# A change to a kernel

A Trainium2 kernel in raw Bass. Each change is traced through the code before it is run; then its result is given, and at the end why.

## The inputs

From the reference program:

~~~python
kernel_name = 'mk_adj_resnorm_d2_adj_r2_edbdba'
_drawn_inputs = setup_inputs
def setup_inputs(seed: int=0):
    np.random.seed(seed)
    _w = jnp.asarray
    def _rec_inputs():
        import jax
        import jax.numpy as jnp
        _gk = jax.random.key(seed)
        x = -0.0005207 + 1.001 * jax.random.normal(jax.random.fold_in(_gk, 1), (8192, 128), jnp.float32)
        _a = jax.random.bernoulli(jax.random.fold_in(_gk, 2), 0.000488281, (8192, 8192))
        _a = jnp.logical_or(_a, jnp.swapaxes(_a, -1, -2))
        _a = jnp.logical_or(_a, jnp.eye(8192, dtype=bool))
        adj = _a.astype(jnp.int32)
        return (x, adj)
    x, adj = _rec_inputs()
    def _L0_gnn_setup():
        import jax, jax.numpy as jnp
        import numpy as np
        ALPHA = 0.2
        MASK_VAL = -9000000000000000.0
        key = jax.random.key(seed)
        k1, k2, k3, k4 = jax.random.split(key, 4)
        N, Fin, Fout = (4096, 128, 128)
        h = jax.random.normal(k1, (N, Fin), dtype=jnp.float32)
        adj = jax.random.randint(k2, (N, N), 0, 2, dtype=jnp.int32)
        W = jax.random.normal(k3, (Fin, Fout), dtype=jnp.float32) * 0.06
        a = jax.random.normal(k4, (2 * Fout, 1), dtype=jnp.float32) * 0.06
        return {'h': h, 'adj': adj, 'W': W, 'a': a}
    _L0_gnn_all = _L0_gnn_setup()
    _L0_gnn_in = {k: v for k, v in _L0_gnn_all.items() if k in ('W', 'a')}
    del _L0_gnn_all
    def _L1_gnn_setup():
        import jax, jax.numpy as jnp
        import numpy as np
        N = 8192
        F_IN = 128
        F_OUT = 128
        key = jax.random.key(seed)
        k1, k2, k3 = jax.random.split(key, 3)
        x = jax.random.normal(k1, (N, F_IN), dtype=jnp.float32)
        adj = jax.random.randint(k2, (N, N), 0, 2, dtype=jnp.int32)
        stdv = np.sqrt(6.0 / (2 * F_IN + F_OUT)).astype(np.float32)
        weight = jax.random.uniform(k3, (2 * F_IN, F_OUT), dtype=jnp.float32, minval=-stdv, maxval=stdv)
        bias = jnp.zeros((F_OUT,), dtype=jnp.float32)
        return {'x': x, 'adj': adj, 'weight': weight, 'bias': bias}
    _L1_gnn_all = _L1_gnn_setup()
    _L1_gnn_in = {k: v for k, v in _L1_gnn_all.items() if k in ('weight', 'bias')}
    del _L1_gnn_all
    return {'x': x, 'adj': adj, 'L0_gnn_W': _L0_gnn_in['W'], 'L0_gnn_a': _L0_gnn_in['a'], 'L1_gnn_weight': _L1_gnn_in['weight'], 'L1_gnn_bias': _L1_gnn_in['bias']}
def setup_inputs(seed=0):
    import zlib
    import numpy as np
    out = dict(_drawn_inputs(seed))
    spreads = {'L1_gnn_bias': (0.0, 0.1)}
    factors = {}
    for name, (base, spread) in spreads.items():
        noise = np.random.default_rng([zlib.crc32(name.encode()), seed]).standard_normal(out[name].shape)
        drawn = base * np.exp(spread * noise) if base else spread * noise
        out[name] = jnp.asarray(drawn.astype(out[name].dtype))
    for name, factor in factors.items():
        out[name] = (out[name] * factor).astype(out[name].dtype)
    return out
~~~

## The kernel

This version passes the check below. Parts that the changes do not touch are left out, as marked.

~~~python
from contextlib import ExitStack
import concourse.bass as bass
from concourse import mybir
ALU = mybir.AluOpType
ACT = mybir.ActivationFunctionType
AX = mybir.AxisListType
F32 = mybir.dt.float32
BF16 = mybir.dt.bfloat16
F16 = mybir.dt.float16
F8 = mybir.dt.float8e4
U16 = mybir.dt.uint16
I32 = mybir.dt.int32
P = 128
BITS = 16
WPT = P // BITS
TPG = 2
GROUP = TPG * P
WPG = TPG * WPT
UNIT = 16
HALF = 8
MASK_SLOTS = 4
BIG = 2.0 ** 80
X_SCALE = 2.0 ** 11
E_SCALE = 2.0 ** 14
F8_ONE = 2.0 ** -9
WIDEST = 10.0
MASKED = 9e15
ADJ_SLOTS = 2
RING_1 = 4
EPS = 1e-5
ALPHA = 0.2
def adj_resnorm_kernel(nc, x, adj, w0, a0, w1, b1, consts, out):
    N, F = x.shape
    NG = N // GROUP
    NJ = N // P
    UPG = NJ // UNIT
    FD = F + 1
    ROW = 2 * FD
    XB = 4
    NX = NJ // XB
    X_SLOTS = 4
    COLS = UNIT * P
    WPU = UNIT * WPG
    s_dram = nc.dram_tensor("s_and_t", [2 * NJ, P], F32, kind="Internal").ap()
    wh_dram = nc.dram_tensor("wh_rows", [N, F], F32, kind="Internal").ap()
    x1_dram = nc.dram_tensor("x1_rows", [N, F], F32, kind="Internal").ap()
    parts_dram = nc.dram_tensor("x1_parts", [N, ROW], F16, kind="Internal").ap()
    ctx = ExitStack()
    with ctx:
        def sb(name, shape, dt):
            return ctx.enter_context(nc.sbuf_tensor(name, shape, dt))
        def sem(name):
            return ctx.enter_context(nc.semaphore(name))
        words = sb("words", [P, NG, NJ * WPG], U16)
        factors = sb("factors", [P, 2, NJ, ROW], F16)
        adj_ring = sb("adj_ring", [P, ADJ_SLOTS, TPG, COLS], I32)
        neg_ring = sb("neg_ring", [P, 2, UNIT, GROUP], BF16)
        pos_ring = sb("pos_ring", [P, MASK_SLOTS, HALF, GROUP], BF16)
        consts_sb = sb("consts_sb", [P, P + WPT], F32)
# ... lines 60 to 91 left out
        early = words[:, 2:NG // 2, :].rearrange("p g w -> p (g w)").bitcast(F32)
        sizes, at, early_of = dict(product=3 * UNIT * F, wq=F + 2, w_turn=P, a_sb=2,
                                   s_turn=P, sum_xb=P), 0, {}
        for name, size in sizes.items():
# ... lines 96 to 102 left out
        ring_1 = adj_ring[:, :, :, :].rearrange("p s t c -> p (s t c)").bitcast(BF16)\
            .rearrange("p (s j r) -> p s j r", s=RING_1, j=UNIT)
        turned = pos_ring[:, 0, :, :].rearrange("p j r -> p (j r)").bitcast(F32)[:, 0:2 * TPG * P]
        acc = [ctx.enter_context(nc.psum_tensor(f"acc{k}", [P, 512], F32)) for k in range(2 * TPG)]
        pack_ps = [ctx.enter_context(nc.psum_tensor(f"pack_ps{k}", [P, 512], F32)) for k in range(2)]
        turn_ps = [ctx.enter_context(nc.psum_tensor(f"turn_ps{k}", [P, 512], F32)) for k in range(2)]
        consts_in, w0_in, a0_in, w1_in, bias_in = (sem(n) for n in "consts_in w0_in a0_in w1_in bias_in".split())
        x_in_sem = [sem(f"x_in{k}") for k in range(X_SLOTS)]
        adj_in = [sem("adj_in0"), sem("adj_in1")]
        s_row_in = [sem("s_row_in0"), sem("s_row_in1")]
        rows_in, rows1_in = sem("rows_in"), sem("rows1_in")
        parts_in = [sem(f"parts_in{k}") for k in range(NJ // HALF)]
        s_out, x1_out, parts_out, y_out = (sem(n) for n in "s_out x1_out parts_out y_out".split())
        pack_w_ok, ones_ok, half_ok, tail_ok = (sem(n) for n in "pack_w_ok ones_ok half_ok tail_ok".split())
        w0_turned, w_turn_ok, wa_made, wa_ok = (sem(n) for n in "w0_turned w_turn_ok wa_made wa_ok".split())
# ... lines 118 to 132 left out
        (low_ok, spread_ok, wide_ok, wh_saved, wh_out, w_t_in, w_wh_in, w_adj_in, w_x_in, w_stored, w_parts_in, w_step,
         w_max, w_exp, w_turned, w_copied, w_sum, w_hidden, w_elu_in, w_elu, w_y, w_stats, w_mv, w_var, w_rstd, w_x1, w_high,
         w_low, w_masks) = (sem(n) for n in (
            "low_ok spread_ok wide_ok wh_saved wh_out w_t_in w_wh_in w_adj_in w_x_in w_stored w_parts_in w_step "
            "w_max w_exp w_turned w_copied w_sum w_hidden w_elu_in w_elu w_y w_stats w_mv w_var w_rstd w_x1 w_high "
            "w_low w_masks").split())
        mask1_ok, mask1_used, acc1_done, copied1, nd1_ok, inv1_ok, mean1_ok, turned1, turned1_ok, proj1_ok, xb1_ok = (
            sem(n) for n in ("mask1_ok mask1_used acc1_done copied1 nd1_ok inv1_ok mean1_ok turned1 turned1_ok "
                             "proj1_ok xb1_ok").split())
        y1_ok, stats1_ok, mv1_ok, var1_ok, rstd1_ok, out_ok = (
# ... lines 143 to 162 left out
        HC = N // 2
        def is_wide(eng):
            eng.wait_ge(wide_ok, 1)
            return eng.value_load(wide_flag[0:1, 0:1], min_val=0, max_val=1)
        block = ctx.enter_context(nc.Block())
        @block.sync
        def _(sp):
            def load_adj(g, c):
                sp.wait_ge(packed, UPG * g + c + 1)
                for t in range(TPG):
                    sp.dma_start(adj_ring[:, c % ADJ_SLOTS, t, :],
                                 adj_tiles[g, t, :, :, c * COLS:(c + 1) * COLS])\
                        .then_inc(adj_in[c % ADJ_SLOTS], 16)
            def load_s(g, slot):
                sp.dma_start(s_row[:, slot, :], s_rows[g, :].partition_broadcast(P)).then_inc(s_row_in[slot], 16)
            def store_x1(g):
                sp.wait_ge(x1_ok, TPG * (g + 1))
                sp.dma_start(x1_rows[g], rows_y[:, :, :]).then_inc(x1_out, 16)
                sp.wait_ge(low_part, g + 1)
                sp.dma_start(parts_rows[g], parts[:, :, :]).then_inc(parts_out, 16)
            def load_x(g, first=False):
                if not first:
                    sp.wait_ge(y_ok, g)
                sp.dma_start(rows_x[:, :, :], x_rows[g]).then_inc(rows_in, 16)
# ... lines 187 to 192 left out
            load_adj(0, 0)
            with sp.Fori(1, NX // X_SLOTS) as n:
                for k in range(X_SLOTS):
                    sp.wait_ge(x_turned, X_SLOTS * (n - 1) + k + 1)
# ... lines 197 to 200 left out
            sp.dma_start(w1_sb[:, :, :], w1.rearrange("(k f) o -> f k o", k=2)).then_inc(w1_in, 16)
            sp.dma_start(bias_row[:, :], b1.partition_broadcast(P)).then_inc(bias_in, 16)
            sp.wait_ge(s_turn_ok, 1)
            sp.dma_start(s_dram, s_turn).then_inc(s_out, 16)
# ... lines 205 to 209 left out
            wide = is_wide(sp)
            with sp.If(wide > 0):
                sp.dma_start(wh_dram.rearrange("(j p) f -> p j f", p=P), wh).then_inc(wh_out, 16)
                sp.wait_ge(wh_out, 16)
            sp.sem_inc(wh_saved, 1)
            def group(g, slot, first=False, adj_next=True, s_next=True):
                if adj_next:
                    for c in range(UPG):
                        load_adj(g + 1, c)
                if not first:
                    store_x1(g - 1)
                    load_x(g)
                if s_next:
                    sp.wait_ge(score_ok, 8 * (g + 1))
                    load_s(g + 2, slot)
            group(0, 0, first=True)
            with sp.Fori(0, NG // 2 - 2) as n:
                group(2 * n + 1, 1)
                group(2 * n + 2, 0)
            group(NG - 3, 1)
            group(NG - 2, 0, s_next=False)
            GPH = HALF // TPG
            for k in range(NJ // HALF):
# ... lines 233 to 239 left out
                sp.dma_start(factors[:, 0, HALF * k:HALF * (k + 1), :], parts_tiles[:, HALF * k:HALF * (k + 1), :])\
                    .then_inc(parts_in[k], 16)
            sp.wait_ge(x1_out, 16 * NG)
            def wide_loads(i):
                sp.wait_ge(w_max, i + 1)
                sp.dma_start(adj_all, adj_rows[i]).then_inc(w_adj_in, 16)
                sp.wait_ge(w_y, i + 1)
                sp.dma_start(rows_x[:, 0, :], x_tile[i]).then_inc(w_x_in, 16)
            with sp.If(wide > 0):
                for k in range(NJ // HALF):
                    sp.wait_ge(parts_in[k], 16)
# ... lines 251 to 255 left out
                sp.dma_start(wh_all, wh_dram.rearrange("(j p) f -> p j f", p=P)).then_inc(w_wh_in, 16)
                with sp.Fori(0, NJ) as i:
                    wide_loads(i)
                    sp.wait_ge(w_x1, i + 1)
# ... lines 260 to 264 left out
            def rows_1(g):
                sp.dma_start(rows_x[:, :, :], x1_rows[g]).then_inc(rows1_in, 16)
            def store_1(g):
                sp.wait_ge(out_ok, TPG * (g + 1))
                sp.dma_start(out_rows[g], rows_y[:, :, :]).then_inc(y_out, 16)
            rows_1(0)
            with sp.Fori(1, NG) as g:
                sp.wait_ge(turned1, g)
                sp.wait_ge(xb1_ok, g)
# ... lines 274 to 278 left out
        def _(pool):
# ... lines 280 to 285 left out
            def make_product(n):
                c, k = n // 2, n % 2
                js = slice(c * UNIT, (c + 1) * UNIT)
                if n >= 3:
                    pool.wait_ge((e_low_ok, f_low_ok)[(n - 3) % 2], (n - 3) // 2 + 1)
                pool.tensor_tensor(product[:, n % 3, :, :], wh[:, js, :],
                                   (e_col, f_col)[k][:, js].unsqueeze(2).to_broadcast([P, UNIT, F]), ALU.mult)\
                    .then_inc(product_ok, 1)
            def low_of_f(c):
                js = slice(c * UNIT, (c + 1) * UNIT)
                pool.wait_ge(high_ok, 2 * c + 2)
                pool.tensor_tensor(factors[:, 1, js, FD:FD + F], product[:, (2 * c + 1) % 3, :, :],
                                   factors[:, 1, js, 0:F], ALU.subtract).then_inc(f_low_ok, 1)
            pool.wait_ge(ef_ok, 2)
            make_product(0)
# ... lines 301 to 305 left out
            def inverse_deviation(n, mv_sem, var_sem, rstd_sem):
                pool.wait_ge(half_ok, 1)
                pool.wait_ge(mv_sem, n)
                pool.tensor_scalar(var_eps, mv[:, :, 1], EPS, None, ALU.add).then_inc(var_sem, TPG)
                pool.wait_ge(var_sem, n)
                pool.tensor_tensor(rstd, var_eps, minus_half, ALU.pow).then_inc(rstd_sem, TPG)
            def softmax_rows(g):
# ... lines 313 to 332 left out
                pool.tensor_scalar(hidden, hidden, 0.0, -1.0, ALU.max, ALU.add).then_inc(relu_ok, 1)
            def elu_and_residual(g, first=False):
                pool.wait_ge(relu_ok, g + 1)
                pool.wait_ge(exp_ok, g + 1)
                pool.tensor_tensor(hidden, hidden, exp_in, ALU.add).then_inc(elu_ok, 1)
                pool.wait_ge(elu_ok, g + 1)
                pool.wait_ge(rows_in, 16 * (g + 1))
                if not first:
                    pool.wait_ge(x1_out, 16 * g)
                pool.tensor_tensor(rows_y[:, :, :], hidden, rows_x[:, :, :], ALU.add).then_inc(y_ok, 1)
            def output_0(g, first=False):
                softmax_rows(g)
                elu_and_residual(g, first)
# ... lines 346 to 357 left out
            output_0(0, first=True)
            with pool.Fori(1, NG) as g:
                output_0(g)
            with pool.If(is_wide(pool) > 0):
                with pool.Fori(TPG, TPG * NJ + 1, TPG) as n:
                    inverse_deviation(n, w_mv, w_var, w_rstd)
            with pool.Fori(TPG, TPG * NG + 1, TPG) as n:
                inverse_deviation(n, mv1_ok, var1_ok, rstd1_ok)
        @block.scalar
        def _(act):
# ... lines 368 to 372 left out
            act.activation(wq[:, F:F + 2], turn_ps[1][:, 0:2], ACT.Copy).then_inc(wa_ok, 1)
            def copy_turned(n, first=False):
                for k in range(2):
                    act.wait_ge(x_turned, 2 * n + k + 1)
                    if not first:
                        act.wait_ge(wh_made, 2 * n + k - 1)
                    act.activation(x_t[:, k, :], turn_ps[k][:, :], ACT.Copy,
                                   accum_out=x_sums[:, bass.ds(2 * n + k, 1)]).then_inc(x_t_ok, 1)
            def copy_words(g, c):
                act.wait_ge(packed, UPG * g + c + 1 + ADJ_SLOTS)
                act.activation(words[:, g, c * WPU:(c + 1) * WPU], pack_ps[c % 2][:, 0:WPU], ACT.Copy)\
                    .then_inc(words_ok, 1)
            copy_turned(0, True)
            with act.Fori(1, NX // 2) as n:
                copy_turned(n)
            act.wait_ge(s_turned, 1)
# ... lines 389 to 398 left out
            def scores(g, slot, h):
                act.wait_ge(mask_used, 8 * g + h + 1)
                for j in range(HALF):
                    a = act.activation(pos_ring[:, h % MASK_SLOTS, j, :], s_row[:, slot, :], ACT.Relu,
                                       bias=t_big[:, h * HALF + j:h * HALF + j + 1], scale=BIG)
                a.then_inc(score_ok, 1)
            def copy_positive(g, first=False):
                if not first:
                    act.wait_ge(elu_ok, g)
                for b in range(TPG):
                    act.wait_ge(acc_done, 3 * g + 2 * b + 1)
                    act.activation(part_sums[:, b, :], acc[2 * b][:, 0:ROW], ACT.Copy,
                                   scale=u_col[:, bass.ds(TPG * g + b, 1)]).then_inc(pos_copied, 1)
            def exponential(g):
                act.wait_ge(exp_in_ok, g + 1)
                act.activation(exp_in, exp_in, ACT.Exp).then_inc(exp_ok, 1)
            def high_parts(g, first=False):
                act.wait_ge(x1_ok, TPG * (g + 1))
                if first:
                    act.wait_ge(tail_ok, 2)
                else:
                    act.wait_ge(parts_out, 16 * g)
                act.activation(parts[:, :, 0:F], rows_y[:, :, :], ACT.Copy, scale=X_SCALE).then_inc(high_part, 1)
            def next_words(g, c, last=False):
                if not (last and c >= 2):
                    copy_words(g + c // 2, (c + 2) % UPG)
            def normalise(g, first=False):
                act.wait_ge(shift_ok, TPG * (g + 1))
                if not first:
                    act.wait_ge(low_part, g)
                for b in range(TPG):
                    act.activation(rows_y[:, b, :], rows_y[:, b, :], ACT.Identity, bias=shift[:, b:b + 1],
                                   scale=rstd[:, b:b + 1]).then_inc(x1_ok, 1)
            def group(g, slot, loads, second=False, last=False):
                act.wait_ge(s_row_in[slot], 16 * loads)
                for h in range(8):
# ... lines 435 to 442 left out
                        copy_positive(g - 1, second)
                    if h == 4:
                        exponential(g - 1)
                    if h == 6:
                        normalise(g - 1, second)
                    if h == 7:
                        high_parts(g - 1, second)
            act.wait_ge(s_row_in[0], 16)
            for c in range(UPG):
                for h in (2 * c, 2 * c + 1):
                    scores(0, 0, h)
                for k in range(2):
                    act.wait_ge(product_ok, 2 * c + k + 1)
                    act.activation(factors[:, k, c * UNIT:(c + 1) * UNIT, 0:F], product[:, (2 * c + k) % 3, :, :],
                                   ACT.Copy)\
                        .then_inc(high_ok, 1)
                next_words(0, c)
            group(1, 1, 1, second=True)
            with act.Fori(1, NG // 2 - 1) as n:
                group(2 * n, 0, n + 1)
                group(2 * n + 1, 1, n + 1)
            group(NG - 2, 0, NG // 2)
            group(NG - 1, 1, NG // 2, last=True)
            copy_positive(NG - 1)
            exponential(NG - 1)
            normalise(NG - 1)
            high_parts(NG - 1)
            with act.If(is_wide(act) > 0):
                with act.Fori(0, NJ) as i:
                    act.wait_ge(w_max, i + 2)
                    for k in range(2):
                        act.activation(prob[k], prob[k], ACT.Exp, bias=neg_max, accum_out=half_sum[:, k:k + 1])\
                            .then_inc(w_exp, 1)
                    for q in range(NX):
                        act.wait_ge(w_turned, NX * i + q + 1)
                        act.wait_ge(w_sum, NX * i + q + 1)
                        act.activation(prob_t[q % 2], turn_ps[q % 2][:, :], ACT.Copy).then_inc(w_copied, 1)
                    act.wait_ge(w_elu_in, i + 1)
                    act.activation(mean_row[:, 0:F], mean_row[:, 0:F], ACT.Exp).then_inc(w_elu, 1)
                    act.wait_ge(w_x1, i + 1)
                    act.activation(parts[:, 0, 0:F], rows_y[:, 0, :], ACT.Copy, scale=X_SCALE).then_inc(w_high, 1)
            def copy_sums(g, banks=(0, 1), ahead=0, first=False):
                if first:
                    act.wait_ge(elu_ok, NG)
                else:
                    act.wait_ge(nd1_ok, g)
                act.wait_ge(acc1_done, g + 1)
                act.activation(part_sums[:, 0, :], acc[banks[0]][:, 0:ROW], ACT.Copy).then_inc(copied1, 1)
                act.wait_ge(mask1_used, UPG * (g + 1) + RING_1 + ahead)
                act.activation(part_sums[:, 1, :], acc[banks[1]][:, 0:ROW], ACT.Copy).then_inc(copied1, 1)
            def copy_turned_1(g, first=False):
                act.wait_ge(turned1, g + 1)
                if not first:
                    act.wait_ge(proj1_ok, g)
                act.activation(turned, turn_ps[0][:, :], ACT.Copy).then_inc(turned1_ok, 1)
            copy_sums(0, ahead=UPG - 1, first=True)
            copy_turned_1(0, True)
            copy_sums(1, banks=(2, 3))
            copy_turned_1(1)
            with act.Fori(2, NG) as g:
                copy_sums(g)
                copy_turned_1(g)
        @block.tensor
        def _(pe):
            pe.sem_inc(mask_used, MASK_SLOTS)
            pe.sem_inc(mask1_used, RING_1)
            pe.wait_ge(consts_in, 16)
            pe.wait_ge(w0_in, 16)
            pe.transpose(turn_ps[0][:, 0:P], wq[:, 0:F], ident).then_inc(w0_turned, 1)
            pe.wait_ge(w_turn_ok, 1)
            pe.wait_ge(a0_in, 16)
            pe.matmul(turn_ps[1][:, 0:2], w_turn, a_sb, start=True, stop=True).then_inc(wa_made, 1)
            pe.wait_ge(wa_ok, 1)
            pe.wait_ge(ones_ok, 1)
            def turn_x(n, k, first=False):
                pe.wait_ge(x_in_sem[k], 16 * (n + 1))
                if not first:
                    pe.wait_ge(x_t_ok, X_SLOTS * n + k - 1)
                for j in range(XB):
                    m = pe.transpose(turn_ps[k % 2][:, j * P:(j + 1) * P], x_in[:, k, j, :], ident)
                m.then_inc(x_turned, 1)
            def make_wh(n, k, first=False):
                pe.wait_ge(x_t_ok, X_SLOTS * n + k + 1)
                if not first:
                    pe.wait_ge(wh_ok, X_SLOTS * n + k - 1)
                for j in range(XB):
                    o = (j % 2) * (F + 2)
                    m = pe.matmul(acc[2 * (k % 2) + j // 2][:, o:o + F + 2], x_t[:, k % 2, j * P:(j + 1) * P], wq,
                                  start=True, stop=True)
                m.then_inc(wh_made, 1)
            def wh_steps(n, first=False, last=False):
                for k in range(X_SLOTS):
                    if k + 1 < X_SLOTS:
                        turn_x(n, k + 1, first and k == 0)
                    elif not last:
                        turn_x(n + 1, 0)
                    make_wh(n, k, first and k < 2)
            def packable(g, c, first=False):
                pe.wait_ge(adj_in[c % ADJ_SLOTS], 32 * (UPG // ADJ_SLOTS * g + c // ADJ_SLOTS + 1))
                if not first:
                    pe.wait_ge(words_ok, UPG * g + c - 1)
            def pack(c):
                for j in range(UNIT):
                    for t in range(TPG):
                        o = (j * TPG + t) * WPT
                        low_bytes = adj_ring[:, c % ADJ_SLOTS, t, j * P:(j + 1) * P].bitcast(F8)\
                            .rearrange("p (c b) -> p c b", b=4)[:, :, 0]
                        m = pe.matmul(pack_ps[c % 2][:, o:o + WPT], low_bytes, pack_w[:, :], start=True, stop=True)
                m.then_inc(packed, 1)
            turn_x(0, 0, True)
            wh_steps(0, first=True)
            with pe.Fori(1, NX // X_SLOTS - 1) as n:
                wh_steps(n)
            pe.wait_ge(pack_w_ok, 1)
            packable(0, 0, first=True)
# ... lines 558 to 564 left out
            pe.matmul(turn_ps[1][:, 0:F], sum_xb, wq[:, 0:F], start=True, stop=True).then_inc(mean_made, 1)
            for c in range(2, UPG):
                packable(0, c)
                pack(c)
            def multiply(g, h, factors_in=False, first=False):
                pe.wait_ge(mask_ok, 8 * g + h + 1)
                for a in range(2 * TPG):
                    b, neg = a // 2, a % 2
                    if factors_in and a < 2:
                        pe.wait_ge((e_low_ok, f_low_ok)[neg], h // 2 + 1)
                    if h == 0 and not first:
                        pe.wait_ge(neg_added if neg else pos_copied, TPG * (g - 1) + b + 1)
                    for j in range(HALF):
                        jj = h * HALF + j
                        mask = neg_ring[:, (h // 2) % 2, (h % 2) * HALF + j, b * P:(b + 1) * P] if neg else \
                            pos_ring[:, h % MASK_SLOTS, j, b * P:(b + 1) * P]
                        m = pe.matmul(acc[a][:, 0:ROW], mask, factors[:, neg, jj, :],
                                      start=(jj == 0), stop=(jj == NJ - 1))
                    if h == 7 and a < 2 * TPG - 1:
                        m.then_inc(acc_done, 1)
                m.then_inc(mask_used, 1)
            def group(g, first=False, last=False):
                for c in range(UPG):
                    for h in (2 * c, 2 * c + 1):
                        if h % 2 and not last:
                            packable(g + 1, c)
                        multiply(g, h, first and h % 2 == 0, first)
                    if not last:
                        pack(c)
            pe.wait_ge(den_hi_ok, 4)
            group(0, first=True)
            with pe.Fori(1, NG - 1) as g:
                group(g)
            group(NG - 1, last=True)
            with pe.If(is_wide(pe) > 0):
                pe.sem_inc(w_sum, 2)
                pe.wait_ge(low_part, NG)
                pe.wait_ge(w_wh_in, 16)
                def wide_turn(i, q):
                    pe.wait_ge(w_copied, NX * i + q + 1)
                    for j in range(XB):
                        tile = prob[q // (NX // 2)][:, (XB * (q % (NX // 2)) + j) * P:(XB * (q % (NX // 2)) + j + 1) * P]
                        m = pe.transpose(turn_ps[q % 2][:, j * P:(j + 1) * P], tile, ident)
                    m.then_inc(w_turned, 1)
                pe.sem_inc(w_copied, 2)
                with pe.Fori(0, NJ) as i:
                    pe.wait_ge(w_exp, 2 * i + 2)
                    pe.wait_ge(w_hidden, i + 1)
                    for q in range(NX):
                        wide_turn(i, q)
                        pe.wait_ge(w_copied, NX * i + q + 3)
                        for j in range(XB):
                            m = pe.matmul(acc[0][:, 0:F], prob_t[q % 2][:, j * P:(j + 1) * P], wh_all[:, XB * q + j, :],
                                          start=(q == 0 and j == 0), stop=(q == NX - 1 and j == XB - 1))
                        m.then_inc(w_sum, 1)
                pe.wait_ge(w_parts_in, 16)
                pe.wait_ge(w_masks, UPG)
            def multiply_1(g, c, js=range(UNIT), banks=(0, 1), first=False):
                pe.wait_ge(mask1_ok, UPG * g + c + 1)
                for b in range(TPG):
                    if c == 0 and banks[0]:
                        pe.wait_ge(neg_added if b else pos_copied, TPG * NG)
                    elif c == 0 and first:
                        pe.wait_ge(neg_added if b else pos_copied, TPG * (NG - 1) + 1)
                    elif c == 0:
                        pe.wait_ge(copied1, TPG * (g - 1) + b + 1)
                    for j in js:
                        jj = c * UNIT + j
                        if first and b == 0 and j % HALF == 0:
                            pe.wait_ge(parts_in[jj // HALF], 16)
                        m = pe.matmul(acc[banks[b]][:, 0:ROW], ring_1[:, c, j, b * P:(b + 1) * P], factors[:, 0, jj, :],
                                      start=(jj == 0), stop=(jj == NJ - 1))
                    if c == UPG - 1 and b == 0 and js[-1] == UNIT - 1:
                        m.then_inc(acc1_done, 1)
                if js[-1] == UNIT - 1:
                    m.then_inc(mask1_used, 1)
            def turn_rows(g, first=False):
                pe.wait_ge(mean1_ok, TPG * (g + 1))
                pe.wait_ge(rows1_in, 16 * (g + 1))
                if not first:
                    pe.wait_ge(turned1_ok, g)
                for k, rows in enumerate((hidden, rows_x)):
                    for b in range(TPG):
                        m = pe.transpose(turn_ps[0][:, (TPG * k + b) * P:(TPG * k + b + 1) * P], rows[:, b, :], ident)
                m.then_inc(turned1, 1)
            def project(g, first=False):
                pe.wait_ge(turned1_ok, g + 1)
                if not first:
                    pe.wait_ge(y1_ok, g)
                for b in range(TPG):
                    for k in range(2):
                        m = pe.matmul(turn_ps[1][:, b * F:(b + 1) * F],
                                      turned[:, (TPG * k + b) * P:(TPG * k + b + 1) * P], w1_sb[:, k, :],
                                      start=(k == 0), stop=(k == 1))
                m.then_inc(proj1_ok, 1)
            def group_1(g):
                for c in range(UPG):
                    multiply_1(g, c)
                    if c == 0:
                        turn_rows(g - 1)
                    if c == 1:
                        project(g - 1)
            pe.wait_ge(w1_in, 16)
            for c in range(UPG - 1):
                multiply_1(0, c, first=True)
            multiply_1(0, UPG - 1, range(HALF), first=True)
            for c in range(UPG - 1):
                multiply_1(1, c, banks=(2, 3))
            multiply_1(0, UPG - 1, range(HALF, UNIT), first=True)
            multiply_1(1, UPG - 1, banks=(2, 3))
            turn_rows(0, first=True)
            multiply_1(2, 0)
            project(0, first=True)
            multiply_1(2, 1)
            turn_rows(1)
            multiply_1(2, 2)
            project(1)
            multiply_1(2, 3)
            with pe.Fori(3, NG) as g:
                group_1(g)
            turn_rows(NG - 1)
            project(NG - 1)
        @block.vector
        def _(dve):
            dve.memset(ones, 1.0).then_inc(ones_ok, 1)
            dve.memset(mean_row[:, F:FD], 1.0).then_inc(one_row_ok, 1)
            dve.memset(parts[:, :, F:FD], 1.0).then_inc(tail_ok, 1)
            dve.memset(parts[:, :, ROW - 1:ROW], 0.0).then_inc(tail_ok, 1)
            def copy_wh(n, k):
                dve.wait_ge(wh_made, 2 * n + k + 1)
                for half in range(2):
                    bank = acc[2 * k + half][:, 0:2 * (F + 2)].rearrange("p (j f) -> p j f", j=2)
                    j0 = 2 * XB * n + XB * k + 2 * half
                    dve.tensor_copy(wh[:, bass.ds(j0, 2), :], bank[:, :, 0:F])
                    d = dve.tensor_copy(cols[:, 0:2, bass.ds(j0, 2)], bank[:, :, F:F + 2].rearrange("p j k -> p k j"))
                d.then_inc(wh_ok, 1)
                dve.wait_ge(wh_ok, 2 * n + k + 1)
                dve.tensor_reduce(wh_top[:, bass.ds(2 * n + k, 1)], wh[:, bass.ds(2 * XB * n + XB * k, XB), :], AX.XY,
                                  ALU.max, apply_absolute_value=True).then_inc(top_ok, 1)
            with dve.Fori(0, NX // 2) as n:
                for k in range(2):
                    copy_wh(n, k)
            dve.tensor_reduce(top_low[:, 0:1], t_col, AX.X, ALU.max).then_inc(t_top_ok, 1)
            dve.tensor_reduce(top_low[:, 1:2], t_col, AX.X, ALU.min).then_inc(low_ok, 1)
            dve.wait_ge(low_ok, 1)
            dve.tensor_scalar(top_low[:, 1:2], top_low[:, 1:2], -1.0, None, ALU.mult).then_inc(low_ok, 1)
            dve.wait_ge(top_ok, NX)
            dve.tensor_reduce(wh_one, wh_top[:, :], AX.X, ALU.max).then_inc(wh_one_ok, 1)
            dve.tensor_scalar(t_big, t_col, BIG, None, ALU.mult).then_inc(t_big_ok, 1)
            dve.wait_ge(x_t_ok, NX)
            dve.tensor_reduce(sum_x, x_sums[:, :], AX.X, ALU.add).then_inc(sum_x_ok, 1)
            dve.wait_ge(sum_x_ok, 1)
            dve.tensor_scalar(sum_xb, ident, 0.0, sum_x, ALU.mult, ALU.add).then_inc(sum_xb_ok, 1)
            dve.wait_ge(t_max_ok, 1)
            dve.tensor_scalar(neg_t, t_max, -1.0, None, ALU.mult).then_inc(neg_ok, 1)
            dve.tensor_scalar(neg_ft, t_max, -ALPHA, None, ALU.mult).then_inc(neg_ok, 1)
            dve.tensor_scalar(y_col, s_col, t_max, None, ALU.add).then_inc(y_ok_col, 1)
            dve.tensor_scalar(t_spread, t_max, top_low[:, 3:4], None, ALU.add).then_inc(spread_ok, 1)
            dve.wait_ge(spread_ok, 1)
            dve.tensor_scalar(wide_flag[:, :], t_spread, WIDEST, None, ALU.is_gt).then_inc(wide_ok, 1)
            dve.wait_ge(y_ok_col, 1)
            dve.tensor_scalar(uy_col, y_col, 1.0 - ALPHA, 0.0, ALU.mult, ALU.min).then_inc(uy_ok, 1)
            dve.tensor_scalar(vy_col, y_col, ALPHA - 1.0, 0.0, ALU.mult, ALU.min).then_inc(uy_ok, 1)
            dve.wait_ge(wh_max_ok, 1)
            dve.tensor_scalar(wh_one, wh_max, 1e-30, None, ALU.max).then_inc(guard_ok, 1)
            dve.wait_ge(guard_ok, 1)
            dve.reciprocal(inv_wh, wh_one).then_inc(inv_ok, 1)
            dve.wait_ge(inv_ok, 1)
            dve.tensor_scalar(scale_e, inv_wh, E_SCALE, None, ALU.mult).then_inc(scale_ok, 1)
            dve.wait_ge(exp_cols_ok, 2)
            dve.wait_ge(scale_ok, 1)
            for k, (col, den) in enumerate(((e_col, e_den), (f_col, f_den))):
                dve.tensor_scalar(den, col, E_SCALE, None, ALU.mult).then_inc(den_ok, 1)
                dve.wait_ge(den_ok, k + 1)
                dve.tensor_copy(factors[:, k, :, F], den).then_inc(den_hi_ok, 1)
# ... lines 740 to 743 left out
            def unpack(g, c, ring, slot, bits=range(BITS)):
                src = words[:, g, c * WPU:(c + 1) * WPU].rearrange("p (j w) -> p j w", j=UNIT)
                dst = ring[:, slot, :, :].bitcast(U16)
                for k in bits:
                    to = dst[:, :, k * WPG:(k + 1) * WPG]
                    if k < 14:
                        d = dve.tensor_scalar(to, src, 14 - k, 0x4000, ALU.logical_shift_left, ALU.bitwise_and)
                    else:
                        d = dve.tensor_scalar(to, src, k - 14, 0x4000, ALU.logical_shift_right, ALU.bitwise_and)
                return d
            def masks(g, c, output=None, second=False):
                dve.wait_ge(mask_used, 8 * g + 2 * c + 2)
                dve.wait_ge(words_ok, UPG * g + c + 1)
# ... lines 757 to 777 left out
            def positive(g, c, k):
                dve.wait_ge(unpacked, UPG * g + c + 1)
                dve.wait_ge(score_ok, 8 * g + 2 * c + k + 1)
                pos = pos_ring[:, (2 * c + k) % MASK_SLOTS, :, :]
                dve.tensor_tensor(pos, pos, neg_ring[:, c % 2, k * HALF:(k + 1) * HALF, :], ALU.min).then_inc(pos_ok, 1)
            def low_of_e(c):
                js = slice(c * UNIT, (c + 1) * UNIT)
                dve.wait_ge(high_ok, 2 * c + 1)
                dve.tensor_tensor(factors[:, 0, js, FD:FD + F], product[:, 2 * c % 3, :, :], factors[:, 0, js, 0:F],
                                  ALU.subtract).then_inc(e_low_ok, 1)
            def add_negative(g, first=False):
                if not first:
                    dve.wait_ge(low_part, g)
                for b in range(TPG):
                    dve.wait_ge(pos_copied, TPG * g + b + 1)
                    if b == 0:
                        dve.wait_ge(acc_done, 3 * g + 2)
                    else:
                        dve.wait_ge(mask_used, 8 * (g + 1) + MASK_SLOTS)
                    dve.scalar_tensor_tensor(out=row_sums[:, b, :], in0=acc[2 * b + 1][:, 0:ROW],
                                             scalar=v_col[:, bass.ds(TPG * g + b, 1)], in1=part_sums[:, b, :],
                                             op0=ALU.mult, op1=ALU.add).then_inc(neg_added, 1)
            def find_empty(g):
                dve.wait_ge(nd_ok, g + 1)
                dve.tensor_scalar(flag, row_sums[:, :, F], 0.0, None, ALU.is_equal).then_inc(flag_ok, 1)
            def invert_sum(g):
                dve.wait_ge(full_ok, g + 1)
                dve.reciprocal(inv_den, row_sums[:, :, F]).then_inc(inv_den_ok, 1)
            def statistics(g, stats_sem, rows_ok=None):
                dve.wait_ge(y_ok if rows_ok is None else rows_ok, g + 1)
                for b in range(TPG):
                    d = dve.bn_stats(stats[:, b, :], rows_y[:, b, :])
                d.then_inc(stats_sem, 1)
            def aggregate(g, stats_sem, mv_sem):
                dve.wait_ge(ones_ok, 1)
                dve.wait_ge(stats_sem, g + 1)
                for b in range(TPG):
                    dve.bn_aggr(mv[:, b, :], stats[:, b, :]).then_inc(mv_sem, 1)
            def normalise(g, rstd_sem, done):
                dve.wait_ge(rstd_sem, TPG * (g + 1))
                for b in range(TPG):
                    dve.tensor_scalar(rows_y[:, b, :], rows_y[:, b, :], mv[:, b, 0:1], rstd[:, b:b + 1],
                                      ALU.subtract, ALU.mult).then_inc(done, 1)
            def group(g, second=False):
                masks(g, 0)
                masks(g, 1, "sums", second)
                masks(g, 2, "statistics")
                masks(g, 3)
# ... lines 826 to 834 left out
            group(1, second=True)
            with dve.Fori(2, NG - 1) as g:
                group(g)
            group(NG - 1)
            def masks_1(g, c, ahead=0):
                dve.wait_ge(mask1_used, UPG * g + c + 1 + ahead)
                unpack(g, c, ring_1, c).then_inc(mask1_ok, 1)
            def means_1(g, first=False):
                dve.wait_ge(copied1, TPG * (g + 1))
                if not first:
                    dve.wait_ge(turned1, g)
                dve.tensor_tensor(nd, part_sums[:, :, 0:FD], part_sums[:, :, FD:ROW], ALU.add).then_inc(nd1_ok, 1)
                dve.wait_ge(nd1_ok, g + 1)
                dve.reciprocal(inv_den, row_sums[:, :, F]).then_inc(inv1_ok, 1)
                dve.wait_ge(inv1_ok, g + 1)
                for b in range(TPG):
                    dve.tensor_scalar(hidden[:, b, :], hidden[:, b, :], inv_den[:, b:b + 1], 1.0 / X_SCALE,
                                      ALU.mult, ALU.mult).then_inc(mean1_ok, 1)
            def add_bias(g, first=False):
                dve.wait_ge(rows1_in, 16 * (g + 1))
                if not first:
                    dve.wait_ge(y_out, 16 * g)
                dve.tensor_tensor(rows_y[:, :, :], rows_x[:, :, :], bias_row[:, :].unsqueeze(1).to_broadcast([P, TPG, F]),
                                  ALU.add).then_inc(xb1_ok, 1)
            def output_1(g):
                dve.wait_ge(xb1_ok, g + 1)
                dve.wait_ge(proj1_ok, g + 1)
                dve.tensor_tensor(rows_y[:, :, :], turn_ps[1][:, 0:TPG * F].rearrange("p (b f) -> p b f", b=TPG),
                                  rows_y[:, :, :], ALU.add).then_inc(y1_ok, 1)
                statistics(g, stats1_ok, y1_ok)
                aggregate(g, stats1_ok, mv1_ok)
                normalise(g, rstd1_ok, out_ok)
            def finish_layer_0():
                add_negative(NG - 1)
                find_empty(NG - 1)
                invert_sum(NG - 1)
                statistics(NG - 1, stats_ok)
                aggregate(NG - 1, stats_ok, mv_ok)
            for c in range(UPG):
                masks_1(0, c)
            finish_layer_0()
            def wide_tile(i):
                steps = [0]
                STEPS = 18
                def then(instruction):
                    steps[0] += 1
                    instruction.then_inc(w_step, 1)
                    dve.wait_ge(w_step, STEPS * i + steps[0])
                dve.wait_ge(w_adj_in, 16 * (i + 1))
                dve.wait_ge(w_sum, NX * i + 2)
                for k in range(2):
                    p, c = prob[k], slice(k * HC, (k + 1) * HC)
                    then(dve.tensor_scalar(p, t_all[:, c], cols[:, 0, bass.ds(i, 1)], None, ALU.add))
                    then(dve.scalar_tensor_tensor(out=p, in0=p, scalar=ALPHA, in1=p, op0=ALU.mult, op1=ALU.max))
                    then(dve.tensor_scalar(adj_01[:, c], adj_all[:, c], 0, None, ALU.is_gt))
                    then(dve.tensor_tensor(p, p, adj_01[:, c], ALU.mult))
                    then(dve.tensor_scalar(adj_01[:, c], adj_01[:, c], -1.0, MASKED, ALU.add, ALU.mult))
                    then(dve.tensor_tensor(p, p, adj_01[:, c], ALU.add))
                    then(dve.tensor_reduce(half_max[:, k:k + 1], p, AX.X, ALU.max))
                then(dve.tensor_reduce(row_max, half_max, AX.X, ALU.max))
                dve.tensor_scalar(neg_max, row_max, -1.0, None, ALU.mult).then_inc(w_max, 1)
                dve.wait_ge(w_exp, 2 * i + 2)
                then(dve.tensor_reduce(row_sum, half_sum, AX.X, ALU.add))
                then(dve.reciprocal(row_sum, row_sum))
                dve.wait_ge(w_sum, NX * (i + 1) + 2)
                dve.tensor_scalar(hidden[:, 0, :], acc[0][:, 0:F], row_sum, None, ALU.mult).then_inc(w_hidden, 1)
                dve.wait_ge(w_hidden, i + 2)
                dve.tensor_scalar(mean_row[:, 0:F], hidden[:, 0, :], 0.0, None, ALU.min).then_inc(w_elu_in, 1)
                dve.wait_ge(w_elu, i + 1)
                then(dve.scalar_tensor_tensor(out=hidden[:, 0, :], in0=hidden[:, 0, :], scalar=0.0,
                                              in1=mean_row[:, 0:F], op0=ALU.max, op1=ALU.add))
                dve.wait_ge(w_x_in, 16 * (i + 1))
                dve.wait_ge(w_stored, 32 * i + 32)
                dve.scalar_tensor_tensor(out=rows_y[:, 0, :], in0=hidden[:, 0, :], scalar=-1.0, in1=rows_x[:, 0, :],
                                         op0=ALU.add, op1=ALU.add).then_inc(w_y, 1)
                dve.wait_ge(w_y, i + 2)
                dve.bn_stats(stats[:, 0, :], rows_y[:, 0, :]).then_inc(w_stats, 1)
                dve.wait_ge(ones_ok, 1)
                dve.wait_ge(w_stats, i + 1)
                dve.bn_aggr(mv[:, 0, :], stats[:, 0, :]).then_inc(w_mv, TPG)
                dve.wait_ge(w_rstd, TPG * (i + 1))
                dve.tensor_scalar(rows_y[:, 0, :], rows_y[:, 0, :], mv[:, 0, 0:1], rstd[:, 0:1],
                                  ALU.subtract, ALU.mult).then_inc(w_x1, 1)
                dve.wait_ge(w_x1, i + 1)
                dve.wait_ge(w_high, i + 1)
                dve.scalar_tensor_tensor(out=parts[:, 0, FD:FD + F], in0=rows_y[:, 0, :], scalar=X_SCALE,
                                         in1=parts[:, 0, 0:F], op0=ALU.mult, op1=ALU.subtract).then_inc(w_low, 1)
                assert steps[0] == STEPS
            with dve.If(is_wide(dve) > 0):
                dve.wait_ge(w_t_in, 16)
                dve.sem_inc(w_hidden, 1)
                with dve.Fori(0, NJ) as i:
                    wide_tile(i)
                for c in range(UPG):
                    unpack(0, c, ring_1, c).then_inc(w_masks, 1)
            dve.wait_ge(bias_in, 16)
            dve.wait_ge(x1_out, 16 * NG)
            def group_1(g):
                for c in range(UPG):
                    if c == UPG // 2:
                        means_1(g - 1)
                        add_bias(g - 1)
                    masks_1(g, c)
                output_1(g - 1)
            for c in range(UPG - 1):
                masks_1(1, c)
            masks_1(1, UPG - 1, ahead=UPG - 1)
            means_1(0, first=True)
            add_bias(0, first=True)
            masks_1(2, 0)
            output_1(0)
            masks_1(2, 1)
            means_1(1)
            add_bias(1)
            masks_1(2, 2)
            masks_1(2, 3)
            output_1(1)
            with dve.Fori(3, NG) as g:
                group_1(g)
            means_1(NG - 1)
            add_bias(NG - 1)
            output_1(NG - 1)
def kernel(x, adj, L0_gnn_W, L0_gnn_a, L1_gnn_weight, L1_gnn_bias):
    import numpy as _np
    import concourse.bacc as _bacc
    from concourse import mybir as _mybir
    from concourse.bass_utils import run_bass_kernel_spmd as _run
    consts = _np.zeros((P, P + WPT), _np.float32)
    consts[:, :P] = _np.eye(P)
    for p in range(P):
        consts[p, P + p % WPT] = 2.0 ** (p // WPT) / F8_ONE
    nc = _bacc.Bacc("TRN2", target_bir_lowering=False, num_devices=1)
    arrays, args = {}, []
    for name, a in (("x", x), ("adj", adj), ("w0", L0_gnn_W), ("a0", L0_gnn_a), ("w1", L1_gnn_weight),
                    ("b1", L1_gnn_bias), ("consts", consts)):
        a = _np.ascontiguousarray(a)
        arrays[f"in_{name}"] = a
        args.append(nc.dram_tensor(f"in_{name}", a.shape, _mybir.dt.from_np(a.dtype), kind="ExternalInput").ap())
    args.append(nc.dram_tensor("out_0", x.shape, _mybir.dt.float32, kind="ExternalOutput").ap())
    adj_resnorm_kernel(nc, *args)
    r = _run(nc, [arrays], core_ids=[0])
    return r.results[0]["out_0"]
~~~

## The check

Each version is built for the chip and then run in the instruction-level simulator with its race detector on. The run must end, and the outputs must be finite and agree with the reference within bounds. A version can fail by a data race, a semaphore race, a deadlock, NaN or inf, wrong values, a read of memory that it has not written, or a refusal by the build. The simulator fills memory that was never written with NaN and refuses most reads of bytes that still belong to an earlier tile. The race detector takes semaphore waits and drains, with what follows from them, as order. Queue order serves between TensorE's matmuls and transposes, except in the row-tile case below; on another engine it does not order a compute instruction's write after an earlier compute instruction's read, whatever the distance. It also counts as data races, when nothing orders them, two engines on one PSUM bank and 32-partition quadrant, reads included; two matmuls from different row tiles of one tiling mode into one bank and quadrant; and two Pool instructions in which different Q7 cores both read or both write the same 16 partitions, the cores being counted from each operand's start partition. A wait on an engine's compute instruction covers its earlier compute instructions. Most reads of SBUF or PSUM bytes last written under another tensor's name are refused, padding included.

## Change 1, to the kernel above

~~~diff
--- before.py
+++ after.py
@@ -497,7 +497,7 @@
                 act.activation(turned, turn_ps[0][:, :], ACT.Copy).then_inc(turned1_ok, 1)
             copy_sums(0, ahead=UPG - 1, first=True)
             copy_turned_1(0, True)
-            copy_sums(1, banks=(2, 3))
+            copy_sums(1, banks=(2, 3), ahead=1)
             copy_turned_1(1)
             with act.Fori(2, NG) as g:
                 copy_sums(g)
@@ -671,15 +671,15 @@
             for c in range(UPG - 1):
                 multiply_1(1, c, banks=(2, 3))
             multiply_1(0, UPG - 1, range(HALF, UNIT), first=True)
+            multiply_1(2, 0)
             multiply_1(1, UPG - 1, banks=(2, 3))
             turn_rows(0, first=True)
-            multiply_1(2, 0)
+            multiply_1(2, 1)
             project(0, first=True)
-            multiply_1(2, 1)
+            multiply_1(2, 2)
             turn_rows(1)
-            multiply_1(2, 2)
+            multiply_1(2, 3)
             project(1)
-            multiply_1(2, 3)
             with pe.Fori(3, NG) as g:
                 group_1(g)
             turn_rows(NG - 1)
@@ -927,10 +927,8 @@
                     wide_tile(i)
                 for c in range(UPG):
                     unpack(0, c, ring_1, c).then_inc(w_masks, 1)
-            dve.wait_ge(bias_in, 16)
-            dve.wait_ge(x1_out, 16 * NG)
-            def group_1(g):
-                for c in range(UPG):
+            def group_1(g, made=0):
+                for c in range(made, UPG):
                     if c == UPG // 2:
                         means_1(g - 1)
                         add_bias(g - 1)
@@ -938,18 +936,22 @@
                 output_1(g - 1)
             for c in range(UPG - 1):
                 masks_1(1, c)
+            masks_1(2, 0)
             masks_1(1, UPG - 1, ahead=UPG - 1)
+            masks_1(2, 1)
+            dve.wait_ge(bias_in, 16)
+            dve.wait_ge(x1_out, 16 * NG)
             means_1(0, first=True)
             add_bias(0, first=True)
-            masks_1(2, 0)
+            masks_1(2, 2)
             output_1(0)
-            masks_1(2, 1)
             means_1(1)
             add_bias(1)
-            masks_1(2, 2)
-            masks_1(2, 3)
+            masks_1(2, 3, ahead=1)
+            masks_1(3, 0)
             output_1(1)
-            with dve.Fori(3, NG) as g:
+            group_1(3, made=1)
+            with dve.Fori(4, NG) as g:
                 group_1(g)
             means_1(NG - 1)
             add_bias(NG - 1)
~~~

### Trace

1. Hunks in diff order.
   - Scalar: `copy_sums(1, banks=(2, 3), ahead=1)` raises one `mask1_used` threshold. It concerns acc[2], acc[3] and `copied1`.
   - Tensor: `multiply_1(2, 0)` moves ahead of `multiply_1(1, UPG - 1, banks=(2, 3))`, and (2,1), (2,2), (2,3) each move up one place. It touches ring_1 slots, acc[0..3], `mask1_used`, `acc1_done`, and waits on `mask1_ok` and `copied1`.
   - Vector: `group_1` gains `made`. The `bias_in` and `x1_out` waits move below the first masks.
   - Vector: masks (2,0) and (2,1) go around (1,3), (2,3) gets `ahead=1`, (3,0) is made early, `group_1(3, made=1)` is peeled and the Fori starts at 4.

2. Constants: N=8192, NJ=64, UPG=4, NG=32, TPG=2, RING_1=4. `mask1_used` starts at 4. The new tensor order brings it to 7 after (0,2), 8, 9, 10 after (1,0..2), 11 after (0,3), 12 after (2,0), 13 after (1,3), 14, 15, 16 after (2,1..3), and 17 after (3,0).

3. Are ring slots overwritten before their matmuls have read them? The wait is `UPG * g + c + 1 + ahead`.
   - Mask (2,0) waits for 9; slot 0's reader (1,0) gives 8.
   - Mask (1,3) waits for 11, which is (0,3).
   - Mask (2,1) waits for 10 against 9. Mask (2,2) waits for 11 against 10.
   - Mask (2,3) waits for 8+3+1+1=13, exactly (1,3). Mask (3,0) waits for 13 against 12.
   - In group 3, c=1 waits for 14, which is (2,1). A middle trip, g=10, c=0, waits for 41; (9,0) gives 41. The last, g=31, c=3, waits for 128, given by (30,3).

   Every overwrite is covered.

4. Does a matmul read a mask not yet made? `mask1_ok` becomes 7 after (1,2), 8 after (2,0), 9 after (1,3), 10 after (2,1), 11, 12, then 13 after (3,0). Matmul (1,3) waits only for 8, which mask (2,0) alone meets. The preceding `multiply_1(2, 0)` on the same queue waits for 9, so mask (1,3) is already complete by then. Matmuls (2,1), (2,2), (2,3) and (3,0) wait for 10, 11, 12 and 13, matching the production order.

5. Scalar threshold: the second copy of group 1 waits for `UPG * (g + 1) + RING_1 + ahead` = 8+4+1 = 13, which is the completion of (1,3). That matches the intended order for acc[3].

6. Are the accumulators free when (2,0) starts? Its banks are (0,1), `first` is False and c is 0, so the third branch applies: `pe.wait_ge(copied1, TPG * (g - 1) + b + 1)`. With g=2, b=0 the value is 3; with b=1 it is 4. Group 0's copies out of acc[0] and acc[1] raise `copied1` to only 2. The third increment belongs to `copy_sums(1, banks=(2, 3), ahead=1)`, whose first copy follows `act.wait_ge(acc1_done, g + 1)`, here 2.

7. Who raises `acc1_done` to 2? The condition is `c == UPG - 1 and b == 0 and js[-1] == UNIT - 1`. The call (0,3) with range(HALF) ends at 7 and gives nothing. The call with range(HALF, UNIT) gives 1. The next is `multiply_1(1, UPG - 1, banks=(2, 3))`, which now stands after `multiply_1(2, 0)` on the tensor queue. No other increment of `copied1` or `acc1_done` appears in the printed lines of those engines.

8. The cycle is closed: tensor (2,0) b=0 waits for `copied1` 3; the scalar copy waits for `acc1_done` 2; matmul (1,3) is queued behind (2,0). Could the mask wait or an earlier event release it? Mask count 9 is reachable, since `mask1_used` 11 is reached, so the tensor engine passes that wait and stops at `copied1`. In the old order (1,3) preceded (2,0), so `acc1_done` 2 was already issued and the wait of 3 was merely stronger than acc[0] needed. The new order turns that excess into a circular wait.

9. The vector engine does not break it. `means_1(0, first=True)` needs `copied1` 2 and can run; `masks_1(2, 2)` needs 11 and can run; `output_0` there is `output_1(0)`, which waits for `proj1_ok` 1, issued after the blocked matmul. It then stops too.

10. Moved waits: the masks now ahead of `x1_out` write ring_1 and read `words`, neither of which is the x1 store's data. `add_bias` and `means_1` still follow both waits, so `rows_y` and `bias_row` stay protected. The layout lines and parts of `group` and `masks` are left out; none changes the printed cycle.

11. Weighing: slot reuse and mask counts hold, and no race is met earlier in the printed order. The circular wait among the tensor and scalar engines does not depend on timing or input and lies on the common path. The forecast is a deadlock at the first matmul of (2,0).

Verdict before the run: it deadlocks (chance of passing: 2 in 100).

### Result

The version deadlocked.

~~~text
DeadlockException: Deadlock detected!
simulate(): machine quiescent with 44 timeline(s) still parked — deadlock:
  core 0 I-1600: parked on SemWait { wait: SyncWait { sync_type: semaphore, id: 233, ant_name: Some("turned1"), wait_mode: sem_ge_imm, wait_value: Some(1), wait_reg: None }, receive_overhead_ns: 8 }
  core 0 I-3566: parked on SemWait { wait: SyncWait { sync_type: semaphore, id: 229, ant_name: Some("copied1"), wait_mode: sem_ge_imm, wait_value: Some(3), wait_reg: None }, receive_overhead_ns: 29 }
~~~

## Trying a fix

Steps 6 to 8 found it: `copied1` 3 is the wait of `multiply_1(2, 0)` for b=0. The parked `turned1` 1 fits `copy_turned_1(0, True)`, ahead of the scalar copy step 8 names; `turn_rows(0, first=True)` is queued behind too. Group 2 reuses group 0's banks, so counts 1 and 2 suffice.

~~~diff
--- before.py
+++ after.py
@@ -620,5 +620,5 @@
                 pe.wait_ge(w_parts_in, 16)
                 pe.wait_ge(w_masks, UPG)
-            def multiply_1(g, c, js=range(UNIT), banks=(0, 1), first=False):
+            def multiply_1(g, c, js=range(UNIT), banks=(0, 1), first=False, back=1):
                 pe.wait_ge(mask1_ok, UPG * g + c + 1)
                 for b in range(TPG):
@@ -628,5 +628,5 @@
                         pe.wait_ge(neg_added if b else pos_copied, TPG * (NG - 1) + 1)
                     elif c == 0:
-                        pe.wait_ge(copied1, TPG * (g - 1) + b + 1)
+                        pe.wait_ge(copied1, TPG * (g - back) + b + 1)
                     for j in js:
                         jj = c * UNIT + j
@@ -672,5 +672,5 @@
                 multiply_1(1, c, banks=(2, 3))
             multiply_1(0, UPG - 1, range(HALF, UNIT), first=True)
-            multiply_1(2, 0)
+            multiply_1(2, 0, back=2)
             multiply_1(1, UPG - 1, banks=(2, 3))
             turn_rows(0, first=True)
~~~

With `back=2` the waits are `copied1` 1 and 2, exactly the copies of acc[0] and acc[1] from group 0, which depend only on (0,3) and earlier work. Then (1,3) and `turn_rows(0, first=True)` follow. From g=3 the old counts stay, since groups 2 onward share banks. The new risk is a too early overwrite, but each bank has its own count. A second fault in the moved masks remains possible; the recounted thresholds show none. Chance of passing: 90 in 100.

The patched version passed the check.

The run confirms that waiting for group 0's copies out of acc[0] and acc[1] removes the deadlock, and that no second fault shows in the check; the patched version was not run on a chip. The patch cures the fault: both banks stay guarded, and the whole reordering is kept. The two moved vector waits and the peeled `group_1(3, made=1)` passed with the rest, but no run tested them alone.

## Why change 1 failed

The deciding rule comes from the code: a wait on an in-order queue must not need an increment that depends, directly or through other queues, on work queued behind it. A bank's wait needs to count only up to the copy that last emptied that bank; a higher count is also safe while nothing it depends on is queued behind the wait. In the kernel before the change, `multiply_1(1, UPG - 1, banks=(2, 3))` and `turn_rows(0, first=True)` both stood ahead of `multiply_1(2, 0)`.

A chip would hang too (not run); the Trainium skill's page on debugging hangs lists unsatisfiable semaphore waits as a cause.

The trace in hindsight. Steps 6 to 8 decided it, and their arithmetic on the tensor engine's wait holds.

Step 8 is incomplete in "the scalar copy waits for `acc1_done` 2": the copy does carry that wait, but the scalar queue stops one call earlier, as the try notes. Steps 6 and 7 leave that earlier wait out, though their numbers hold.

Step 9 misnames the call with "`output_0` there", and then gives the printed one, `output_1(0)`; its conclusion holds.

The counts of steps 2 to 5 recompute correctly: `mask1_used` 11, 12, 13 for (0,3), (2,0), (1,3), and `mask1_ok` 8 and 9. The patched version leaves those orders as they are, and its passing run supports the closures of steps 3 to 5. Step 10 notes left-out lines, but the verdict does not rest on them.

To carry over. When work is moved earlier on an in-order queue, recompute each wait value it carries, list every wait ahead of the needed increment on the producer's queue, and see that none of them depends on work now queued behind the moved work. A threshold that counts the previous group although the bank's last user was an older one can become circular.
